# A change to a kernel

A Trainium2 kernel in Tile for eight cores. Each change is traced through the code before it is run; then its result is given, and at the end why.

## The inputs

From the reference program:

~~~python
kernel_name = 'mk_seq_postln_d2_jaxref_r8_4a9e5d'
~~~

The reference program's inputs, by name, type and shape, before any split over the cores:

~~~text
L0_attn_x: bfloat16 [2, 1024, 128]
L0_attn_Wq: bfloat16 [128, 128]
L0_attn_Wk: bfloat16 [128, 128]
L0_attn_Wv: bfloat16 [128, 128]
L0_ffn_router_w: bfloat16 [128, 8]
L0_ffn_w1: bfloat16 [8, 128, 512]
L0_ffn_b1: bfloat16 [8, 512]
L0_ffn_w2: bfloat16 [8, 512, 128]
L0_ffn_b2: bfloat16 [8, 128]
L1_attn_Wq: bfloat16 [128, 16, 64]
L1_attn_Wkv_down: bfloat16 [128, 32]
L1_attn_Wk_up: bfloat16 [32, 16, 64]
L1_attn_Wv_up: bfloat16 [32, 16, 64]
L1_attn_Wout: bfloat16 [16, 64, 128]
L1_ffn_gate_w: bfloat16 [8, 128]
L1_ffn_gate_b: bfloat16 [8]
L1_ffn_w1: bfloat16 [8, 512, 128]
L1_ffn_b1: bfloat16 [8, 512]
L1_ffn_w2: bfloat16 [8, 128, 512]
L1_ffn_b2: bfloat16 [8, 128]
~~~

## The kernel

This version passes the check below. Parts that the changes do not touch are left out, as marked.

~~~python
import numpy as np
import ml_dtypes
import concourse.bass as bass
from concourse import mybir
from concourse.masks import make_identity
BF = mybir.dt.bfloat16
HF = mybir.dt.float16
F32 = mybir.dt.float32
U32 = mybir.dt.uint32
ALU = mybir.AluOpType
ACTF = mybir.ActivationFunctionType
AX = mybir.AxisListType
GROUP = [list(range(8))]
P = 128
# ... lines 15 to 33 left out
def core_table():
    rows = []
    for c in range(8):
# ... lines 37 to 45 left out
        rows.append(np.concatenate([m1, w], axis=1))
    return np.concatenate(rows, axis=0).astype(ml_dtypes.bfloat16)
class Lazy:
    def __init__(self, tile, steps=(), cols=None):
        self.tile, self.steps, self.cols = tile, steps, cols
    def __getitem__(self, key):
        cols = None
        if self.cols is not None and not self.steps:
            ks = key if isinstance(key, tuple) else (key,)
            cols = 1
            for k, n in zip(list(ks)[1:] + [slice(None)] * (len(self.tile.shape) - len(ks)), self.tile.shape[1:]):
                cols *= len(range(*k.indices(n))) if isinstance(k, slice) else 1
        return Lazy(self.tile, self.steps + (("__getitem__", (key,), {}),), cols)
    def _step(self, name, args, kw):
        return Lazy(self.tile, self.steps + ((name, args, kw),), self.cols if name == "rearrange" else None)
    def rearrange(self, *args, **kw):
        return self._step("rearrange", args, kw)
    def get(self):
        v = self.tile.real
        for name, args, kw in self.steps:
# ... lines 66 to 73 stand in the diff
    def __init__(self, rec, name):
        self.rec, self.name = rec, name
    def __getattr__(self, method):
        return lambda *args, **kw: self.rec.add(self.name, method, args, kw)
class Op:
# ... lines 79 to 85 stand in the diff
        self.writer, self.readers = {}, {}
        for e in ("tensor", "scalar", "vector", "gpsimd", "sync"):
            setattr(self, e, Engine(self, e))
    @staticmethod
# ... lines 90 to 95 left out
    def size(a):
        if isinstance(a, Lazy):
            return a.cols or 0
        n = 1
        for d in a.shape[1:]:
            n *= d
        return n
    def cost(self, eng, method, outs, ins, kw):
        real = [a for a in outs + ins if not isinstance(a, Lazy)]
        n = max([self.size(a) for a in (ins if method in ("tensor_reduce", "bn_stats") else real)] or [0])
        if eng == "tensor":
            f32 = any(a.dtype == F32 for a in real)
            if method == "transpose":
                return 130.0 if f32 else 66.0
            n = self.size(ins[1])
            if f32:
                return 240.0
            if n < 64:
                return 26.0 if self.size(ins[0]) == P else 49.0
            return n * 0.514
        psum = any(isinstance(a, Lazy) for a in outs + ins)
        if eng == "scalar":
            extra = sum(93 for k in ("bias", "scale", "accum_out") if self.is_ap(kw.get(k)))
            return (51 if psum else 93) + 0.834 * n + extra
        if eng == "gpsimd":
            if method == "memset":
                return 28 + 0.84 * n
            return 123 + n * (0.83 if len(ins) < 2 else 5.0 if method == "tensor_scalar" else 1.85)
# ... lines 124 to 127 left out
        half = all(a.dtype in (BF, HF) for a in real if self.size(a) > 8)
        if method == "scalar_tensor_tensor":
            return 129 + 1.04 * n
        if method == "tensor_scalar":
            return (129 if len([a for a in ins if self.is_ap(a)]) > 1 else 70) + (0.26 if half and not psum else 1.04) * n
        if psum:
            f32 = any(a.tile.dt == F32 for a in outs + ins if isinstance(a, Lazy))
# ... lines 135 to 137 left out
    def add(self, eng, method, args, kw):
        outs = [kw[k] for k in ("out", "accum_out") if k in kw]
# ... lines 140 to 142 left out
        ins = [a for a in pos if self.is_ap(a)]
# ... lines 144 to 147 left out
        self.op(eng, fire, [self.key(a) for a in ins] + [a.tensor.name for a in self.also], [self.key(a) for a in outs], self.cost(eng, method, outs, ins, kw))
    def op(self, eng, fire, reads, writes, cost, lat=0.0):
        o = Op()
        o.n, o.eng, o.fire, o.cost, o.lat = len(self.ops), eng, fire, cost, lat
        o.deps, o.users, o.ready, o.start = {}, [], 0.0, None
        o.banks = {k for k in list(reads) + list(writes) if isinstance(k, Bank)}
        def after(p, raw):
            if p is not o:
                if p.eng != eng or p.lat:
                    d = p.lat + self.CROSS[p.eng]
                elif eng == "tensor" or not raw:
# ... lines 159 to 162 left out
        for k in reads:
            o.ready = max(o.ready, self.arrive.get(k, 0.0))
# ... lines 165 to 167 left out
            self.readers.setdefault(k, []).append(o)
        for k in writes:
# ... lines 170 to 172 left out
            for p in self.writer.get(k, []):
                after(p, False)
                if p.eng != eng:
                    same.append(p)
            self.writer[k] = [o]
            self.readers[k] = []
        for k in o.banks:
            k.left += 1
        self.ops.append(o)
    def schedule(self):
        ops = self.ops
        for o in ops:
            for p, d in o.deps.items():
                ops[p].users.append((o, d))
        for o in reversed(ops):
            o.prio = o.cost + max([u.prio + d for u, d in o.users] or [0.0])
            o.left = len(o.deps)
        free = {e: 0.0 for e in self.CROSS}
        slots = {t: [None] * n for t, n in self.SLOTS.items()}
        ready = {e: [o for o in ops if o.eng == e and not o.left] for e in free}
        order = []
        def slot_time(o):
            at, use = 0.0, {}
# ... lines 196 to 210 stand in the diff
            for e, queue in ready.items():
                for o in queue:
                    s = slot_time(o)
                    if s is None:
                        continue
                    at = max(free[e], o.ready, s[0])
                    k = (at, -o.prio)
# ... lines 218 to 225 stand in the diff
            if o.eng == "tensor" and at < 5000.0:
                o.cost *= 1.6
            free[o.eng] = at + o.cost
            for b in o.banks:
                b.left -= 1
                b.done = max(b.done, at + o.cost + self.CROSS[o.eng])
            for u, d in o.users:
                u.ready = max(u.ready, at + o.cost + d)
                u.left -= 1
                if not u.left:
                    ready[u.eng].append(u)
            order.append(o)
        return order
    def issue(self, order, pools, warm):
        busy, held = 0.0, {}
        for o in order:
            for b in o.banks:
                b.left += 1
        for o in order:
            gap = o.start - busy
            if o.eng == "tensor" and gap > 250:
                idle = [(b.done if b else 0.0, tag, i) for tag, n in self.SLOTS.items() for i in range(n)
                        for b in [held.get((tag, i))] if b is None or (b.left == 0 and b.done < busy + 60)]
                if idle:
                    _, tag, i = min(idle)
                    self.extra = getattr(self, "extra", 0) + 1
                    shape = [P, 2, 512] if tag == "S" else [P, 512]
                    ps = pools[tag].tile(shape, F32, name=f"warm_{self.extra}", tag=f"{tag}{i}")
# ... lines 254 to 261 stand in the diff
            o.fire()
class Direct:
    def __init__(self, nc):
        self.nc = nc
    def __getattr__(self, name):
        return getattr(self.nc, name)
    def op(self, eng, fire, *args):
        fire()
class Kernel:
# ... lines 271 to 295 stand in the diff
        self.nc.also = ()
    def _mm(self, out, lhsT, rhs, start, stop, skip):
        return self.nc.tensor.matmul(out, lhsT=lhsT, rhs=rhs, start=start, stop=stop, skip_group_check=skip)
    def warm(self, ps, n):
        for _ in range(n):
            self.real.tensor.matmul(ps, lhsT=self.zz[:, 0:P], rhs=self.zz[:, 0:P], start=True, stop=True)
    def copy(self, eng, out, in_):
        if eng == "a":
            self.nc.scalar.copy(out, in_)
        elif eng == "v":
# ... lines 306 to 308 left out
    def load(self):
        nc, ins, t = self.nc, self.ins, self.t
        nc = self.real
        def ld(out, in_, at=0.0):
            nc.sync.dma_start(out=out, in_=in_)
            self.nc.arrive[out.tensor.name] = max(self.nc.arrive.get(out.tensor.name, 0.0), 1000.0 * at)
        x = ins["L0_attn_x"]
        self.zz = t([P, 512], BF, "zz")
        nc.vector.memset(self.zz[:], 0.0)
        self.xk = [t([P, 4, P], BF, "xk") for _ in range(2)]
        xr = x[0].rearrange("(h p m) d -> h p m d", p=P, m=4)
        self.wqkv = [t([P, P], BF, "wqkv") for _ in range(3)]
        ld(out=self.xk[0][:], in_=xr[0], at=3.3)
        nc.scalar.dma_start(out=self.wqkv[0][:], in_=ins["L0_attn_Wq"][:, :])
        nc.scalar.dma_start(out=self.wqkv[1][:], in_=ins["L0_attn_Wk"][:, :])
        self.nc.arrive[self.wqkv[0].tensor.name], self.nc.arrive[self.wqkv[1].tensor.name] = 3000.0, 3700.0
        ld(out=self.xk[1][:], in_=xr[1], at=3.9)
# ... lines 326 to 331 left out
        ld(out=self.cc[:], in_=core[bass.ds(pid * P, P), :], at=4.4)
        self.m1, self.w3 = self.cc[:, 0:32], self.cc[:, 32:56]
        ld(out=self.wqkv[2][:], in_=ins["L0_attn_Wv"][:, :], at=4.9)
        self.b1p = [t([P, 512], BF, "b1p") for _ in range(2)]
        self.b2p = [t([P, P], BF, "b2p") for _ in range(2)]
# ... lines 337 to 340 left out
        ld(out=self.wq1[:], in_=ins["L1_attn_Wq"].rearrange("d h k -> d (h k)"), at=5.3)
        self.wkv1 = t([32, 2, P], BF, "wkv1")
        ld(out=self.wkv1[:, 0, :], in_=ins["L1_attn_Wk_up"].rearrange("c h k -> c (h k)"), at=5.9)
# ... lines 344 to 346 left out
        self.rw = t([P, 8], BF, "rw")
# ... lines 348 to 360 left out
        self.kvd = t([P, 32], BF, "kvd")
# ... lines 362 to 365 left out
        ld(out=self.w2s[:], in_=ins["L1_ffn_w2"][0], at=14.6)
        self.gw = t([8, P], BF, "gw")
        ld(out=self.gw[:], in_=ins["L1_ffn_gate_w"][:, :], at=14.7)
        self.gb = t([1, 8], BF, "gb")
        ld(out=self.gb[:], in_=ins["L1_ffn_gate_b"][:].unsqueeze(0), at=14.8)
        ld(out=self.b1p[1][0:8, :], in_=ins["L1_ffn_b1"][:, :], at=14.9)
        ld(out=self.b2p[1][0:8, :], in_=ins["L1_ffn_b2"][:, :], at=15.0)
    def consts(self):
        nc, t = self.nc, self.t
        self.real.scalar.preload_act_table_set("natural_log_exp_and_others")
# ... lines 376 to 378 left out
        self.ident = self.identb[:]
        self.identh = t([P, P], HF, "identh")
        make_identity(nc, self.identh[:])
        self.identf = t([P, P], F32, "identf")
        make_identity(nc, self.identf[:])
# ... lines 384 to 390 left out
        self.onesb = t([P, P], BF, "onesb")
        nc.vector.memset(self.onesb[:], 1.0)
# ... lines 393 to 396 left out
    def table(self):
# ... lines 398 to 403 left out
        for e in range(8):
            nc.vector.tensor_scalar(self.tbl[:, e, :], self.identh[:], float(e + 1), -1.0, op0=ALU.mult, op1=ALU.add)
    def consts2(self):
        nc, t = self.nc, self.t
        self.KT, self.V = [], []
        for tt in range(2):
            KT = [t([P, 4, P], HF, "KT") for _ in range(4)]
            for k in KT:
                nc.gpsimd.memset(k[:], 0.0)
            V = t([P, 4, 33], BF, "V")
# ... lines 414 to 425 stand in the diff
        nc.gpsimd.memset(self.owner[:], 1.0)
        for sign, base in ((1, 0), (-1, 63)):
            nc.gpsimd.affine_select(out=self.owner[:], in_=self.owner[:], pattern=[[sign, 512]], compare_op=ALU.is_ge, fill=0.0,
                                    base=base, channel_multiplier=-64 * sign)
        self.first = t([P, 8], HF, "first")
        nc.gpsimd.tensor_scalar(self.first[:], self.iota8[:], 0.5, None, op0=ALU.mult)
        self.rwf = t([P, 8], F32, "rwf")
        nc.gpsimd.tensor_copy(self.rwf[:], self.rw[:])
        self.upperh = t([P, P], HF, "upperh")
        nc.gpsimd.tensor_copy(self.upperh[:], self.upper)
        self.revh = t([P, P], HF, "revh")
# ... lines 437 to 443 stand in the diff
            o = 256 * h
            nc.tensor.transpose(pw[0:64, o:o + 128], self.wq1[:, k], self.ident)
            nc.tensor.transpose(pw[0:64, o + 128:o + 160], self.wkv1[:, 0, k], self.ident[0:32, 0:32])
# ... lines 447 to 458 stand in the diff
                self.mm(po[q:q + 32, 0:128], wt[:, h, 160:192], self.wo1[:, h, :])
        wvo = t([P, P], HF, "wvo")
        nc.scalar.copy(wvo[:], po[:, 0:128])
        yield
        self.wqk = t([P, 8, 64], HF, "wqkall")
        self.wvoall = t([P, 8, P], HF, "wvoall")
        self.allgather("aw", [(self.wqk, wqk[:]), (self.wvoall, wvo[:])])
# ... lines 466 to 470 left out
            r = slice(64 * s, 64 * s + 64)
            self.nc.gpsimd.tensor_copy(self.wv4[r], wvp[r, s])
    def ffn1_weights(self):
        nc, t = self.nc, self.t
# ... lines 475 to 500 stand in the diff
        yield
    def ffn1_send(self, after):
        self.allgather("w1", [(self.wall1, self.w1p[:])], [after])
        self.allgather("w2", [(self.wall2, self.w2p[:])], [after])
# ... lines 505 to 513 left out
    def allgather(self, stream, pairs, after=()):
        def fire():
            outs = [e[:] for e, _ in pairs]
            with self.tc.collective(replica_groups=GROUP, shared_outs=outs, sems=1, stream=stream) as cc:
                (recv,) = cc.sems
                for e, src in pairs:
                    cc.remote_dma_broadcast_einops(e[:], src, remote_sem=recv, repeat="R p f -> S p R f")
                cc.wait_inc(recv, 16 * len(pairs), acquire=outs)
        size = sum(8 * 2 * src.shape[0] * src.shape[1] for _, src in pairs)
        self.nc.op("gpsimd", fire, [src.tensor.name for _, src in pairs] + list(after), [e.tensor.name for e, _ in pairs], 300.0, 650.0 + size / 360.0)
    def ln_stats(self, z):
# ... lines 525 to 527 left out
        mv = t([P, 2], F32, "mv")
        nc.vector.bn_aggr(mv[:], st[:])
        return mv
    def ln_rstd(self, mv):
        nc = self.nc
        rs = self.t([P, 1], F32, "rs")
        nc.scalar.activation(rs[:], mv[:, 1:2], ACTF.Ln, bias=self.eps[:])
        nc.scalar.activation(rs[:], rs[:], ACTF.Exp, scale=-0.5)
        return rs
    def ln_apply(self, z, mv, rs, out):
        self.nc.vector.tensor_scalar(out, z[:], mv[:, 0:1], rs[:], op0=ALU.subtract, op1=ALU.mult)
    def g_lnroute(self, key, z, res):
        nc, t = self.nc, self.t
        wf, swn = self.router[key[0]]
        ps = self.psM()
        nc.tensor.transpose(ps[:, 0:P], z[:], self.identf[:])
# ... lines 544 to 548 left out
        mv = t([P, 2], F32, "mv")
        nc.vector.bn_aggr(mv[:], st[:])
        pl = self.psM()
        self.mm(pl[:, 0:8], zf[:], wf[:])
        yield
        rs = self.ln_rstd(mv)
        lg = t([P, 8], F32, "lg")
        nc.vector.scalar_tensor_tensor(lg[:], swn[:], mv[:, 0:1], pl[:, 0:8], op0=ALU.mult, op1=ALU.add)
        yield
        if key[0] == 1:
            nc.vector.scalar_tensor_tensor(lg[:], lg[:], rs[:], self.gbb[:], op0=ALU.mult, op1=ALU.add)
# ... lines 560 to 566 left out
        layer, tt = key
# ... lines 568 to 570 left out
        self.ln_apply(z, mv, rs, x16[:])
        x = t([P, P], F32, "x")
        nc.gpsimd.tensor_scalar(x[:], z[:], mv[:, 0:1], rs[:], op0=ALU.subtract, op1=ALU.mult)
        res.update(x=x, x16=x16, ix=ix)
        yield
        if layer == 0:
            nmx = t([P, 1], F32, "nmx")
            nc.vector.tensor_scalar(nmx[:], mx[:, 0:1], -1.0, rs[:], op0=ALU.mult, op1=ALU.mult)
            ex = t([P, 8], F32, "ex")
            es = t([P, 1], F32, "es")
            nc.scalar.activation(ex[:], lg[:], ACTF.Exp, bias=nmx[:], scale=rs[:], accum_out=es[:])
            nc.vector.reciprocal(self.gate[:, tt:tt + 1], es[:])
            yield
        pc = self.psM()
# ... lines 585 to 587 left out
        self.mm(pc[:, 0:8], self.ones[:], self.first[:], start=False, stop=True)
        own = t([P, 8], F32, "own")
        slot = t([P, 1], F32, "slot")
        nc.vector.scalar_tensor_tensor(own[:], pc[:, 0:8], 1.0, oh, op0=ALU.mult, op1=ALU.mult, accum_out=slot[:])
# ... lines 592 to 603 stand in the diff
        xd = [t([P, 256], HF, "xd") for _ in range(2)]
        for half in range(2):
            ps = self.psM()
            for k in (1, 0):
# ... lines 608 to 614 stand in the diff
        h = [t([P, 512], HF, "h") for _ in range(4)]
        for c in range(4):
            for e in range(8):
                self.mm(banks[c][:, 64 * e:64 * e + 64], self.w1c(layer, e, c), xd[e // 4][:, 64 * (e % 4):64 * (e % 4) + 64], start=False, stop=(e == 7), skip=True)
            if c % 2 == 0:
                nc.scalar.activation(h[c][:], banks[c], ACTF.Relu)
            else:
                nc.vector.tensor_scalar(h[c][:], banks[c], 0.0, None, op0=ALU.max)
        yield
        selT = [t([P, 4, P], HF, "selT") for _ in range(2)]
        for k in range(2):
            ps = self.psM(HF)
            for s in range(4):
                nc.tensor.transpose(ps[:, s * P:(s + 1) * P], sel[k][:, s * P:(s + 1) * P], self.identh[:])
            self.copy("va"[k], selT[k][:], ps[:, 0:512].rearrange("p (s n) -> p s n", s=4))
        Y = [t([P, 2, P], HF, "Y") for _ in range(2)]
        ps = [self.psM() for _ in range(2)]
# ... lines 632 to 641 left out
        for k in range(2):
            py = self.psM()
# ... lines 644 to 647 left out
    def masks(self, r):
# ... lines 649 to 651 left out
        r["dg"] = t([P, 8, P], HF, "dg", pool=self.wk)
        nc.vector.tensor_scalar(r["dg"][:], self.tbl[:], ixf[:], None, op0=ALU.is_equal)
        nc.vector.tensor_scalar(self.ohp[:, 0:8], self.iota8f[:], ixf[:], None, op0=ALU.is_equal)
    def g_ffn(self, key, r, bank, eng):
# ... lines 656 to 659 left out
        xm = [t([P, 4, P], HF, "xm", pool=self.wk) for _ in range(2)]
        for half in range(2):
            ps = bank()
            self.mm(ps, x16[:], dg[:, 4 * half:4 * half + 4, :].rearrange("p e n -> p (e n)"))
            self.copy(eng[half], xm[half][:], ps.rearrange("p (e n) -> p e n", e=4))
        po = self.psM(HF)
        nc.tensor.transpose(po[:, 0:P], self.ohp[:], self.identh[:])
        ohT = t([P, P], HF, "ohT")
        self.copy(eng[0], ohT[:], po[:, 0:P])
# ... lines 669 to 671 left out
        for k in range(2):
            p = bank()
# ... lines 674 to 678 left out
            hk = t([P, 2, P], HF, "hk", pool=self.wk)
            h.append(hk)
            src = p[:, 0:256].rearrange("p (c n) -> p c n", c=2)
            if eng[k] == "a":
                nc.scalar.activation(hk[:], src, ACTF.Relu)
# ... lines 684 to 686 left out
        Y = [t([P, 4, P], HF, "Yd", pool=self.wk) for _ in range(2)]
        ps = [bank(), bank()]
# ... lines 689 to 692 left out
        for half in range(2):
            for c in range(2):
                self.mm(ps[half], h[1][:, c, :], self.w2r(layer, half, 2 + c), start=False, stop=(c == 1))
            self.copy(eng[half], Y[half][:], ps[half].rearrange("p (e n) -> p e n", e=4))
        yield
        py = self.psM()
        self.mm(py[:, 0:P], ohT[:], self.b2p[layer][:], start=True, stop=False)
        for e in range(8):
            self.mm(py[:, 0:P], dg[:, e, :], Y[e // 4][:, e % 4, :], start=False, stop=(e == 7))
# ... lines 702 to 714 stand in the diff
        self.xT = [t([P, 4, P], BF, "xTk") for _ in range(2)]
# ... lines 716 to 731 stand in the diff
        xt(0)
        q(0)
        xt(1)
        pv = self.psM(BF)
        nc.tensor.transpose(pv[:, 0:P], self.wqkv[2][:], self.ident)
        self.wvT = t([P, P], BF, "wvT")
        nc.scalar.copy(self.wvT[:], pv[:, 0:P])
# ... lines 739 to 749 left out
    def scores0(self, tt):
        ps = self.psS()
        for h in range(tt + 1):
            last = h == tt
            if last:
                self.mm(ps[:, h, :], self.ident, self.pat[:, bass.ds(self.j3, 4), :].rearrange("p m k -> p (m k)"), start=True, stop=False)
            self.mm(ps[:, h, :], self.qT0[tt][:], self.xT[h][:].rearrange("d m p -> d (m p)"), start=not last, stop=True)
# ... lines 757 to 761 left out
    def exp0(self, tt, ps, nm):
        pr = self.t([P, 4 * tt + 4, P], HF, "pr")
        rsum = self.t([P, 1], F32, "rsum")
        self.nc.scalar.activation(pr[:].rearrange("p (h m) k -> p h (m k)", m=4), ps[:, 0:tt + 1, :], ACTF.Exp, bias=nm[:], accum_out=rsum[:])
        return pr, rsum
    def g_attn0(self, tt, out):
        nc, t = self.nc, self.t
# ... lines 769 to 775 stand in the diff
        for h in range(tt + 1):
            self.copy(("a", "va")[tt][h], pT[h][:], pts[h][:, 0:512].rearrange("p (m q) -> p m q", m=4))
        rinv = t([P, 1], F32, "rinv")
        nc.vector.reciprocal(rinv[:], rsum[:])
        yield
        py = self.psM()
# ... lines 782 to 784 left out
        nc.vector.scalar_tensor_tensor(z[:], py[:, 0:P], rinv[:], self.xk[tt][:, bass.ds(self.j, 1), :].rearrange("p o d -> p (o d)"), op0=ALU.mult, op1=ALU.add)
        yield
        yield from self.g_lnroute((0, tt), z, out)
    def pos_send(self):
        self.ev = self.t([P, 8, 16], HF, "ohall")
        self.allgather("pos", [(self.ev, self.oh[0][:].rearrange("p t e -> p (t e)"))])
    def g_positions(self):
        nc, t = self.nc, self.t
        E = []
        for k in range(3):
            w = t([P, 8, 16], HF, f"E{k}")
            nc.gpsimd.tensor_tensor(w[:], self.ev[:], self.w3[:, 8 * k:8 * k + 8].unsqueeze(2).to_broadcast([P, 8, 16]), op=ALU.mult)
            E.append(w)
        yield
        EA, EB, EC = E
        pp = self.psM()
# ... lines 801 to 804 left out
        self.mm(pp[:, 0:P], self.identh[:], flat(EB), start=False, stop=False, skip=True)
# ... lines 806 to 810 left out
        for tt in range(2):
            prod = t([P, 8, 8], F32, "prod")
            nc.vector.tensor_tensor(prod[:], o[:, :, tt, :], self.oh[0][:, tt, :].unsqueeze(1).to_broadcast([P, 8, 8]), op=ALU.mult)
            nc.vector.tensor_reduce(cnt[:, tt:tt + 1], prod[:], axis=AX.XY, op=ALU.add)
        self.sgate = t([P, 2], F32, "sgate")
        nc.vector.scalar_tensor_tensor(self.sgate[:], cnt[:], 255.5, self.gate[:], op0=ALU.is_lt, op1=ALU.mult)
        yield
    def g_finish0(self, tt, r):
        nc, t = self.nc, self.t
        z = t([P, P], F32, "z2")
        nc.vector.scalar_tensor_tensor(z[:], r["y"][:, 0:P], self.sgate[:, tt:tt + 1], r["x"][:], op0=ALU.mult, op1=ALU.add)
        mv = self.ln_stats(z)
# ... lines 823 to 828 stand in the diff
        nc.gpsimd.tensor_scalar(x2[:], z[:], mv[:, 0:1], rs[:], op0=ALU.subtract, op1=ALU.mult)
        r["x2"] = x2
        yield
        ps = self.psM(HF)
        nc.tensor.transpose(ps[:, 0:P], xh[:], self.identh[:])
# ... lines 834 to 848 stand in the diff
        nc.vector.tensor_copy(qT[:, :, ::-1, :], pq[:].rearrange("p (g c i) -> p g c i", g=4, c=4))
        r["qT"] = qT
        yield
        KT = self.KT[tt]
        own = every[:, bass.ds(self.b4, 4), :].rearrange("p r (m i) -> p m r i", m=4)
# ... lines 854 to 856 left out
    def values(self, tt):
        nc = self.nc
        pv = self.psM(HF)
# ... lines 860 to 866 stand in the diff
        q1 = qT[:, hp // 2].rearrange("p c i -> p (c i)")
# ... lines 868 to 884 stand in the diff
            nc.scalar.activation(pt[:], S[:], ACTF.Exp)
        return pt
# ... lines 887 to 893 stand in the diff
                self.mm(O[0:w, 33 * h:33 * h + 33], pt[:, q, col:col + w], V[:, m, :], start=(first and m == 0 and q == 0), stop=False, skip=True)
    def g_attn1(self, tt, r):
        nc, t = self.nc, self.t
# ... lines 897 to 899 left out
        for hp in range(8):
            if tt == 1:
                units.append((hp, 0, False, hp % 4 == 0))
            units.append((hp, tt, True, tt == 0 and hp % 4 == 0))
        n = len(units)
        late = []
        pt = self.scores1(units[0][0], units[0][1], qT, units[0][2])
        yield
        O = None
        for i, (hp, tk, diag, first) in enumerate(units):
            if i + 1 < n:
                u = units[i + 1]
                nxt = self.scores1(u[0], u[1], qT, u[2])
                if i == 0:
# ... lines 914 to 920 stand in the diff
                f()
            late = []
            if 2 * i + 2 == n or i + 1 == n:
                half = 0 if 2 * i + 2 == n else 1
                Ov = O[:, 0:264].rearrange("p (h c) -> p h c", c=33)
# ... lines 926 to 928 left out
                nc.vector.tensor_tensor(o[:], Ov[:, :, 0:32], rc.unsqueeze(2).to_broadcast([P, 8, 32]), op=ALU.mult)
                late.append(lambda o=o, half=half: self.turn1(o, pys, half))
            yield
# ... lines 932 to 938 stand in the diff
    def check1(self):
        nc, t = self.nc, self.t
        r = self.rall[:].rearrange("p t k h -> p (t k h)")
# ... lines 942 to 945 left out
        ps = self.psM()
# ... lines 947 to 952 left out
        every = t([32, 8, 48], HF, "okall")
        self.allgather("ok", [(every, row[:])])
        tot = t([1, 2], F32, "oktot")
        nc.vector.tensor_reduce(tot[:, 0:1], every[0:1, :, 0:32], axis=AX.XY, op=ALU.add)
        nc.vector.tensor_reduce(tot[:, 1:2], every[0:1, :, 32:48], axis=AX.XY, op=ALU.max)
        nc.vector.tensor_scalar(tot[:, 1:2], tot[:, 1:2], 64.5, None, op0=ALU.is_gt)
        self.bad = t([1, 1], mybir.dt.int32, "bad")
        nc.vector.scalar_tensor_tensor(self.bad[:], tot[:, 0:1], float(8 * 32 * P), tot[:, 1:2], op0=ALU.is_lt, op1=ALU.add)
    def safe1(self, tt, r):
# ... lines 962 to 964 left out
        for half in range(2):
            o = t([P, 8, 32], HF, "on")
            for h in range(8):
                hh = 8 * half + h
                S = self.psS()
                q1 = r["qT"][:, hh // 4].rearrange("p c i -> p (c i)")
                for k in range(tt + 1):
                    self.mm(S[:, k, :], q1, self.KT[k][hh % 4][:].rearrange("p m k -> p (m k)"), start=True, stop=(k < tt))
                for m in range(4):
                    self.mm(S[:, tt, m * P:(m + 1) * P], self.hide[:, m, :], self.identb[:], start=False, stop=(m == 3))
                nm = t([P, 1], F32, "nms", pool=self.wk)
                nc.vector.tensor_reduce(nm[:], S[:, 0:tt + 1, :], axis=AX.XY, op=ALU.max, negate=True)
                pr = t([P, nb, P], BF, f"prs{tt}", pool=self.wk)
# ... lines 978 to 984 stand in the diff
                    nc.vector.tensor_copy(pT[:], pt[:, 0:512].rearrange("p (m q) -> p m q", m=4))
                    for m in range(4):
                        self.mm(O[:, 0:33], pT[:, m, :], self.V[k][:, m, :], start=(k == 0 and m == 0), stop=(k == tt and m == 3))
                rc = t([P, 1], F32, "rcs", pool=self.wk)
                nc.vector.reciprocal(rc[:], O[:, 32:33])
                nc.vector.tensor_scalar(o[:, h, :], O[:, 0:32], rc[:], None, op0=ALU.mult)
            self.turn1(o, pys, half)
        r["late"], r["pys"] = [], pys
    def again(self, r):
        nc, t = self.nc, self.t
        self.hide = t([P, 4, P], BF, "hide")
        nc.vector.memset(self.hide[:], 0.0)
        for m in range(4):
            if m:
                nc.vector.memset(self.hide[:, m, P - 32 * m:P], NEG)
            nc.vector.tensor_scalar(self.hide[:, m, 96 - 32 * m:128 - 32 * m], self.m1, -1.0, -NEG, op0=ALU.add, op1=ALU.mult)
        self.table()
        def all_of(*gens):
            for g in gens:
                for _ in g:
                    pass
        for k in range(2):
            all_of(self.g_ffn((0, k), r[k], self.bankH, "av"), self.g_finish0(k, r[k]))
            self.values(k)
        for k in range(2):
            self.safe1(k, r[k])
            all_of(self.g_post1(k, r[k]), self.g_ffn((1, k), r[k], self.bankH, "av"), self.g_finish1(k, r[k]))
    def g_post1(self, tt, r):
# ... lines 1013 to 1016 left out
        py = self.psM()
# ... lines 1018 to 1020 left out
        nc.vector.tensor_tensor(z[:], py[:, 0:P], r["x2"][:], op=ALU.add)
        yield
        yield from self.g_lnroute((1, tt), z, r)
    def g_finish1(self, tt, r):
        nc, t = self.nc, self.t
        z = t([P, P], F32, "z4")
        nc.vector.tensor_tensor(z[:], r["y"][:, 0:P], r["x"][:], op=ALU.add)
        mv = self.ln_stats(z)
        yield
        rs = self.ln_rstd(mv)
        yield
        x4 = t([P, P], BF, "x4")
        self.ln_apply(z, mv, rs, x4[:])
        every = self.t([P, 8, P], BF, "outall")
        self.allgather(f"out{tt}", [(every, x4[:])])
        o = self.out.rearrange("b (t p r) d -> t p b (r d)", t=2, r=4)
        self.nc.op("sync", lambda: self.real.sync.dma_start(out=o[tt], in_=every[:].rearrange("p (b r) d -> p b (r d)", b=2)), [every.tensor.name], [f"out{tt}"], 2000.0)
        yield
    def run(self):
        t = self.t
        rec = self.nc = Recorder(self.real)
        self.load()
        self.consts()
        self.oh = [t([P, 2, 8], HF, "oh") for _ in range(2)]
        self.gate = t([P, 2], F32, "gate")
        self.rall = t([P, 2, 2, 8], F32, "rall")
        self.router = [None, None]
        self.consts2()
        self.attn0_prep()
        self.late_exp()
        self.v1()
        r = [{}, {}]
        def all_of(*gens):
# ... lines 1054 to 1064 stand in the diff
        all_of(self.ffn1_weights())
        self.ffn1_send(r[1]["lat"])
        for k in range(2):
            all_of(self.g_attn1(k, r[k]), self.g_post1(k, r[k]))
        all_of(self.g_slots(1, r))
        for k in range(2):
            all_of(self.g_finish1(k, r[k]))
        self.check1()
# ... lines 1073 to 1079 stand in the diff
            self.again(r)
def kernel(tc, ins, outs):
    with (
# ... lines 1083 to 1089 stand in the diff
~~~

## The check

Each version is built for the chip and then run in the instruction-level simulator with its race detector on. The run must end, and the outputs must be finite and agree with the reference within bounds. A version can fail by a data race, a semaphore race, a deadlock, NaN or inf, wrong values, a read of memory that it has not written, or a refusal by the build. The simulator fills memory that was never written with NaN and refuses most reads of bytes that still belong to an earlier tile. Tile gives a tile its slot at its first write; tiles of one tag take their slots in the order in which the code first writes them, while other ready work may be reordered; a deadlock over slots is found when the kernel is built.

## Change 1, to the kernel above

~~~diff
--- before.py
+++ after.py
@@ -66,8 +66,8 @@
             v = v[args[0]] if name == "__getitem__" else getattr(v, name)(*args, **kw)
         return v
 class Bank(Lazy):
-    def __init__(self, pool, tag, shape, dt, name):
-        self.pool, self.tag, self.shape, self.dt, self.name = pool, tag, shape, dt, name
+    def __init__(self, tag, shape, dt, name, strict):
+        self.tag, self.shape, self.dt, self.name, self.strict = tag, shape, dt, name, strict
         self.real, self.slot, self.left, self.done = None, None, 0, 0.0
         Lazy.__init__(self, self, (), 1)
 class Engine:
@@ -79,7 +79,7 @@
     __slots__ = ("eng", "fire", "cost", "lat", "deps", "users", "banks", "prio", "left", "ready", "start", "n")
 class Recorder:
     CROSS = {"tensor": 190.0, "scalar": 150.0, "vector": 150.0, "gpsimd": 150.0, "sync": 0.0}
-    SLOTS = {"S": 2, "h": 2, "m": 2}
+    SLOTS = {"S": 3, "m": 2}
     def __init__(self, nc):
         self.nc = nc
         self.ops, self.arrive = [], {}
@@ -196,15 +196,16 @@
             for b in o.banks:
                 if b.slot is None:
                     best = None
-                    for i, old in enumerate(slots[b.tag]):
-                        if (b.tag, i) in use.values():
-                            continue
-                        t = 0.0 if old is None else (old.done if old.left == 0 else None)
-                        if t is not None and (best is None or t < best[0]):
-                            best = (t, i)
+                    for tag in ("S",) if b.tag == "S" else ("m",) if b.strict else ("m", "S"):
+                        for i, old in enumerate(slots[tag]):
+                            if (tag, i) in use.values():
+                                continue
+                            t = 0.0 if old is None else (old.done if old.left == 0 else None)
+                            if t is not None and (best is None or t < best[0] - (250.0 if tag != best[1] else 0.0)):
+                                best = (t, tag, i)
                     if best is None:
                         return None
-                    at, use[b] = max(at, best[0]), (b.tag, best[1])
+                    at, use[b] = max(at, best[0]), best[1:]
             return at, use
         while len(order) < len(ops):
             pick = None
@@ -218,8 +219,20 @@
                     if pick is None or k < pick[0]:
                         pick = (k, o, s[1])
             (at, _), o, use = pick
+            best = 1.0
+            for p in ready[o.eng]:
+                if p is o or p.ready >= at + o.cost:
+                    continue
+                s = slot_time(p)
+                if s is None:
+                    continue
+                a = max(free[o.eng], p.ready, s[0])
+                gain = max(at + o.prio, at + o.cost + p.prio) - max(a + p.prio, a + p.cost + o.prio)
+                if gain > best:
+                    best, pick = gain, ((a, 0), p, s[1])
+            (at, _), o, use = pick
             for b, (tag, i) in use.items():
-                b.slot = i
+                b.slot = (tag, i)
                 slots[tag][i] = b
             ready[o.eng].remove(o)
             o.start = at
@@ -254,8 +267,12 @@
                     warm(ps[:, 0, 0:P] if tag == "S" else ps[:, 0:P], int(0.6 * gap / 66))
             for b in o.banks:
                 if b.real is None:
-                    b.real = b.pool.tile(b.shape, b.dt, name=b.name, tag=f"{b.tag}{b.slot}")
-                    held[b.tag, b.slot] = b
+                    tag, i = b.slot
+                    if tag == b.tag:
+                        b.real = pools[tag].tile(b.shape, b.dt, name=b.name, tag=f"{tag}{i}")
+                    else:
+                        b.real = pools[tag].tile([P, 2, b.shape[1]], b.dt, name=b.name, tag=f"{tag}{i}")[:, 0, :]
+                    held[b.slot] = b
                 b.left -= 1
             if o.eng == "tensor":
                 busy = o.start + o.cost
@@ -271,25 +288,23 @@
     def __init__(self, tc, ins, outs, pools):
         self.real = tc.nc
         self.tc, self.nc, self.ins, self.out = tc, tc.nc, ins, outs[0]
-        self.sb, self.wk, self.pS, self.pH, self.pM = pools
+        self.sb, self.wk, pS, pM = pools
+        self.pools = {"S": pS, "m": pM}
         self.n = 0
     def t(self, shape, dt=BF, name="t", pool=None):
         self.n += 1
         return (pool or self.sb).tile(shape, dt, name=f"{name}_{self.n}", tag=name if pool else f"{name}_{self.n}")
-    def bank(self, tag, cols, dt):
+    def bank(self, tag, cols, dt, strict=False):
         self.n += 1
         k = 1 if dt == F32 else 2
         shape = [P, 2, 512 * k] if tag == "S" else [P, cols * k]
-        pool = {"S": self.pS, "h": self.pH, "m": self.pM}[tag]
         if isinstance(self.nc, Direct):
-            return pool.tile(shape, dt, name=f"ps{tag}_{self.n}", tag=f"{tag}{self.n % 2}")
-        return Bank(pool, tag, shape, dt, f"ps{tag}_{self.n}")
+            return self.pools[tag].tile(shape, dt, name=f"ps{tag}_{self.n}", tag=f"{tag}{self.n % 2}")
+        return Bank(tag, shape, dt, f"ps{tag}_{self.n}", strict)
     def psS(self, dt=F32):
         return self.bank("S", 1024, dt)
-    def psH(self, dt=F32):
-        return self.bank("h", 512, dt)
-    def psM(self, dt=F32):
-        return self.bank("m", 512, dt)
+    def psM(self, dt=F32, strict=False):
+        return self.bank("m", 512, dt, strict)
     def mm(self, out, lhsT, rhs, start=True, stop=True, skip=False, after=()):
         self.nc.also = after
         self._mm(out, lhsT, rhs, start, stop, skip)
@@ -414,12 +429,6 @@
             nc.gpsimd.memset(V[:], 1.0)
             self.KT.append(KT)
             self.V.append(V)
-        self.pt = []
-        for k in range(4):
-            pt = t([P, 2, 512], BF, "PT")
-            nc.gpsimd.memset(pt[:, :, 288:416], 0.0)
-            self.pt.append(pt)
-        self.npt = 0
         self.slots = t([P, 512], HF, "slots")
         nc.gpsimd.iota(self.slots[:], pattern=[[1, 512]], base=0, channel_multiplier=0, allow_small_or_imprecise_dtypes=True)
         self.owner = t([P, 512], HF, "owner")
@@ -437,7 +446,7 @@
         nc.gpsimd.tensor_copy(self.revh[:], self.rev)
     def attn1_weights(self):
         nc, t = self.nc, self.t
-        pw = self.psS(BF)[:, 0, :]
+        pw = self.psM(BF)
         wt = t([64, 2, 192], HF, "wt")
         for h in range(2):
             k = slice(64 * h, 64 * h + 64)
@@ -447,12 +456,12 @@
             nc.tensor.transpose(pw[0:64, o + 160:o + 192], self.wkv1[:, 1, k], self.ident[0:32, 0:32])
         nc.scalar.copy(wt[:], pw[0:64, 0:512].rearrange("p (h f) -> p h f", h=2)[:, :, 0:192])
         yield
-        pk = self.psS()[:, 0, :]
+        pk = self.psM()
         for h in range(2):
             self.mm(pk[:, 32 * h:32 * h + 32], wt[:, h, 0:128], wt[:, h, 128:160])
         wqk = t([P, 64], HF, "wqk")
         nc.scalar.mul(wqk[:], pk[:, 0:64], 0.125)
-        po = self.psS()[:, 0, :]
+        po = self.psM()
         for d in range(2):
             for h in range(2):
                 q = 64 * d + 32 * h
@@ -475,26 +484,26 @@
         self.wall1 = t([P, 8, 512], BF, "wall1")
         self.wall2 = t([P, 8, 512], BF, "wall2")
         self.w1p = t([P, 512], BF, "w1p")
-        p1 = self.psH(BF)
+        p1 = self.psM(BF)
         for c in range(4):
             nc.tensor.transpose(p1[:, c * P:(c + 1) * P], self.w1s[:, c, :], self.ident)
         nc.vector.tensor_copy(self.w1p[:], p1[:, 0:512])
         yield
         self.w2p = t([P, 512], BF, "w2p")
-        p2 = self.psH(BF)
+        p2 = self.psM(BF)
         w2v = self.w2s[:].rearrange("d (p c) -> d c p", c=4)
         for c in range(4):
             nc.tensor.transpose(p2[:, c * P:(c + 1) * P], w2v[:, c, :], self.ident)
         nc.vector.tensor_copy(self.w2p[:], p2[:, 0:512])
         yield
-        pg = self.psH(BF)
+        pg = self.psM(BF)
         nc.tensor.transpose(pg[:, 0:8], self.gw[:], self.ident[0:8, 0:8])
         gwf = t([P, 8], F32, "gwf")
         nc.vector.tensor_copy(gwf[:], pg[:, 0:8])
         gwb = t([P, 8], BF, "gwb")
         nc.vector.tensor_copy(gwb[:], gwf[:])
-        self.router[1] = self.router_sums(gwb[:], gwf)
-        pb = self.psH()
+        self.router[1] = gwf, self.minus_sums(gwb[:], 8)
+        pb = self.psM()
         self.mm(pb[:, 0:8], self.onesb[0:1, :], self.gb[:])
         self.gbb = t([P, 8], F32, "gbb")
         nc.vector.tensor_copy(self.gbb[:], pb[:, 0:8])
@@ -592,12 +601,12 @@
         res["sel"] = t([P, 512], HF, "sel")
         nc.vector.tensor_scalar(res["sel"][:], self.slots[:], slot[:], None, op0=ALU.is_equal)
         yield
-    def router_sums(self, w, wf):
-        ps = self.psH()
-        self.mm(ps[:, 0:8], self.onesb[:], w)
-        swn = self.t([P, 8], F32, "swn")
-        self.nc.vector.tensor_scalar(swn[:], ps[:, 0:8], -1.0, None, op0=ALU.mult)
-        return wf, swn
+    def minus_sums(self, w, n):
+        ps = self.psM()
+        self.mm(ps[:, 0:n], self.onesb[:], w)
+        swn = self.t([P, n], F32, "swn")
+        self.nc.vector.tensor_scalar(swn[:], ps[:, 0:n], -1.0, None, op0=ALU.mult)
+        return swn
     def g_slots(self, layer, r):
         nc, t = self.nc, self.t
         sel = [q["sel"] for q in r]
@@ -608,7 +617,7 @@
                 self.mm(ps[:, 0:256], r[k]["x16"][:], sel[k][:, 256 * half:256 * half + 256], start=(k == 1), stop=(k == 0))
             self.copy("av"[half], xd[half][:], ps[:, 0:256])
         yield
-        banks = [self.bankH(), self.bankS(), self.bankH(), self.bankS()]
+        banks = [self.bankH() for _ in range(4)]
         b1 = self.b1p[layer][:].rearrange("e (p c) -> e c p", c=4)
         for c in range(4):
             self.mm(banks[c], b1[:, c, :], self.owner[:], start=True, stop=False, skip=True, after=[sel[1][:]])
@@ -702,13 +711,11 @@
         r["y"] = py
         yield
     def bankH(self):
-        return self.psH()[:]
-    def bankS(self):
-        return self.psS()[:, 0, :]
+        return self.psM()[:]
     def attn0_prep(self):
         nc, t = self.nc, self.t
         sc = 1.0 / np.sqrt(128.0)
-        pa = self.psH()
+        pa = self.psM()
         self.mm(pa[:, 0:P], self.wqkv[0][:], self.wqkv[1][:])
         self.A = t([P, P], HF, "A")
         nc.scalar.mul(self.A[:], pa[:, 0:P], sc)
@@ -716,16 +723,16 @@
         self.qT0 = [t([P, P], HF, "qT0") for _ in range(2)]
         self.v0 = [t([P, 4, P], HF, "v0") for _ in range(2)]
         def xt(h):
-            px = self.psS(BF)
+            px = self.psM(BF)
             for m in range(4):
-                nc.tensor.transpose(px[:, 0, m * P:(m + 1) * P], self.xk[h][:, m, :], self.ident)
-            nc.vector.tensor_copy(self.xT[h][:], px[:, 0, 0:512].rearrange("p (m q) -> p m q", m=4))
+                nc.tensor.transpose(px[:, m * P:(m + 1) * P], self.xk[h][:, m, :], self.ident)
+            nc.vector.tensor_copy(self.xT[h][:], px[:, 0:512].rearrange("p (m q) -> p m q", m=4))
         def q(h):
-            pq = self.psH()
+            pq = self.psM()
             self.mm(pq[:, 0:P], self.A[:], self.xT[h][:, bass.ds(self.j, 1), :].rearrange("d o i -> d (o i)"))
             nc.scalar.copy(self.qT0[h][:], pq[:, 0:P])
         def v(h):
-            pv = self.psH()
+            pv = self.psM()
             for m in range(4):
                 self.mm(pv[:, m * P:(m + 1) * P], self.xT[h][:, m, :], self.wvT[:])
             self.copy("av"[h], self.v0[h][:], pv[:].rearrange("p (m d) -> p m d", m=4))
@@ -769,7 +776,7 @@
         nb = 4 * (tt + 1)
         pr, rsum = self.e0[tt]
         pT = [t([P, 4, P], HF, "pT") for _ in range(tt + 1)]
-        pts = [self.psH(HF) for _ in range(tt + 1)]
+        pts = [self.psM(HF) for _ in range(tt + 1)]
         for m in range(nb):
             nc.tensor.transpose(pts[m // 4][:, (m % 4) * P:(m % 4 + 1) * P], pr[:, m, :], self.identh[:])
         yield
@@ -823,6 +830,24 @@
         yield
         rs = self.ln_rstd(mv)
         yield
+        ps = self.psM()
+        nc.tensor.transpose(ps[:, 0:P], z[:], self.identf[:])
+        zT = t([P, P], HF, "z2T")
+        nc.vector.tensor_copy(zT[:], ps[:, 0:P])
+        pz = self.psM()
+        self.mm(pz[:, 0:32], zT[:], self.kvd[:])
+        zl = t([P, 32], HF, "zl")
+        nc.vector.scalar_tensor_tensor(zl[:], self.kvs[:], mv[:, 0:1], pz[:, 0:32], op0=ALU.mult, op1=ALU.add)
+        D = t([P, P], HF, "rsd")
+        nc.vector.tensor_scalar(D[:], self.identh[:], rs[:], None, op0=ALU.mult)
+        pl = self.psM()
+        self.mm(pl[0:32, 0:P], zl[:], D[:])
+        lt = t([32, P], HF, "lat")
+        nc.vector.tensor_copy(lt[:], pl[0:32, 0:P])
+        every = t([32, 8, P], HF, "latall")
+        self.allgather(f"lat{tt}", [(every, lt[:])])
+        r["lat"] = every.tensor.name
+        yield
         xh = t([P, P], HF, "x2h")
         self.ln_apply(z, mv, rs, xh[:])
         x2 = t([P, P], F32, "x2")
@@ -834,15 +859,7 @@
         xT = t([P, P], HF, "xT")
         nc.vector.tensor_copy(xT[:], ps[:, 0:P])
         yield
-        pl = self.psM()
-        self.mm(pl[0:32, 0:P], self.kvd[:], xT[:])
-        lt = t([32, P], HF, "lat")
-        nc.vector.tensor_copy(lt[:], pl[0:32, 0:P])
-        every = t([32, 8, P], HF, "latall")
-        self.allgather(f"lat{tt}", [(every, lt[:])])
-        r["lat"] = every.tensor.name
-        yield
-        pq = self.psH()
+        pq = self.psM()
         for g in range(4):
             self.mm(pq[:, g * P:(g + 1) * P], self.wqk[:, 2 * g:2 * g + 2, :].rearrange("p r f -> p (r f)"), xT[:])
         qT = t([P, 4, 4, 32], HF, "qT1")
@@ -860,7 +877,7 @@
         for m in range(4):
             nc.tensor.transpose(pv[:, P * m:P * m + P], self.KT[tt][0][:, m, :], self.identh[:])
         nc.vector.tensor_copy(self.V[tt][:, :, 0:32], pv[:, 0:512].rearrange("p (m c) -> p m c", m=4)[:, :, 0:32])
-    SEG = (0, 128, 224, 320)
+    SEG = (0, 128, 224, 288)
     def scores1(self, hp, tk, qT, diag):
         nc = self.nc
         KT = self.KT[tk]
@@ -868,17 +885,15 @@
         S = self.psS()
         for m in range(4):
             w = P - 32 * m if diag else P
-            col = (self.SEG[m] if m < 3 else 288) if diag else P * m
+            col = self.SEG[m] if diag else P * m
             for q in range(2):
                 self.mm(S[:, q, col:col + w], KT[(2 * hp + q) % 4][:, m, :], q1[:, 0:w])
         if diag:
-            pt = self.pt[self.npt % 4]
-            self.npt += 1
-            nc.scalar.activation(pt[:, :, 0:288], S[:, :, 0:288], ACTF.Exp)
-            nc.scalar.activation(pt[:, :, 320:352], S[:, :, 288:320], ACTF.Exp)
+            pt = self.t([P, 2, 320], BF, "PT", pool=self.wk)
+            nc.scalar.activation(pt[:], S[:, :, 0:320], ACTF.Exp)
             mk = self.m1.unsqueeze(1).unsqueeze(1).to_broadcast([P, 2, 2, 32])
             for v in (pt[:, :, 96:288].rearrange("p h (s w) -> p h s w", w=96)[:, :, :, 0:32],
-                      pt[:, :, 256:384].rearrange("p h (s w) -> p h s w", w=64)[:, :, :, 0:32]):
+                      pt[:, :, 256:320].rearrange("p h (s w) -> p h s w", w=32)):
                 nc.vector.tensor_tensor(v, v, mk, op=ALU.mult)
         else:
             pt = self.t([P, 2, 512], BF, "PB", pool=self.wk)
@@ -887,7 +902,7 @@
     def pv1(self, hp, tk, pt, O, diag, first):
         V = self.V[tk]
         for m in range(4):
-            w = (P, 96, 96, 96)[m] if diag else P
+            w = P - 32 * m if diag else P
             col = self.SEG[m] if diag else P * m
             for q in range(2):
                 h = (2 * hp + q) % 8
@@ -914,7 +929,7 @@
                     self.values(tt)
                 yield
             if first:
-                O = self.psM()
+                O = self.psM(strict=True)
             self.pv1(hp, tk, pt, O, diag, first)
             pt = nxt
             for f in late:
@@ -932,7 +947,7 @@
         r["late"], r["pys"] = late, pys
     def turn1(self, o, pys, half):
         nc = self.nc
-        po = self.psH(HF)
+        po = self.psM(HF)
         for s in range(2):
             nc.tensor.transpose(po[:, s * P:(s + 1) * P], o[:, 4 * s:4 * s + 4, :].rearrange("p h c -> p (h c)"), self.revh[:])
         nc.vector.tensor_copy(pys[:, half], po[:, 0:256].rearrange("p (s q) -> p s q", s=2))
@@ -978,7 +993,7 @@
                 nc.scalar.activation(pr[:].rearrange("p (h m) k -> p h (m k)", m=4), S[:, 0:tt + 1, :], ACTF.Exp, bias=nm[:])
                 O = self.psM()
                 for k in range(tt + 1):
-                    pt = self.psH(BF)
+                    pt = self.psM(BF)
                     pT = t([P, 4, P], BF, "pTs", pool=self.wk)
                     for m in range(4):
                         nc.tensor.transpose(pt[:, m * P:(m + 1) * P], pr[:, 4 * k + m, :], self.ident)
@@ -1054,11 +1069,12 @@
             for g in gens:
                 for _ in g:
                     pass
-        self.router[0] = self.router_sums(self.rw[:], self.rwf)
+        self.router[0] = self.rwf, self.minus_sums(self.rw[:], 8)
         all_of(self.g_attn0(0, r[0]), self.g_attn0(1, r[1]), self.attn1_weights())
         self.attn1_weights2()
         self.pos_send()
         all_of(self.g_positions())
+        self.kvs = self.minus_sums(self.kvd[:], 32)
         all_of(self.g_slots(0, r))
         for k in range(2):
             all_of(self.g_finish0(k, r[k]))
@@ -1073,7 +1089,7 @@
         order = rec.schedule()
         E = mybir.EngineType
         with self.tc.manual_schedule(engines={E.PE, E.Activation, E.DVE, E.Pool}):
-            rec.issue(order, {"S": self.pS, "h": self.pH, "m": self.pM}, self.warm)
+            rec.issue(order, self.pools, self.warm)
         self.nc = Direct(self.real)
         bad = self.real.values_load(self.bad[:], min_val=0, max_val=2)
         with self.tc.If(bad > 0):
@@ -1083,7 +1099,6 @@
         tc.sbuf_pool(name="sbuf", bufs=1) as sb,
         tc.sbuf_pool(name="work", bufs=4) as wk,
         tc.psum_pool(name="pS", bufs=1) as pS,
-        tc.psum_pool(name="pH", bufs=1) as pH,
         tc.psum_pool(name="pM", bufs=1) as pM,
     ):
-        Kernel(tc, ins, outs, (sb, wk, pS, pH, pM)).run()
+        Kernel(tc, ins, outs, (sb, wk, pS, pM)).run()
~~~

### Trace

**Step 1. The hunks in order.**
- `Bank` drops `pool` and gains `strict`.
- `SLOTS` becomes `{"S": 3, "m": 2}`.
- `slot_time` lets a non-strict "m" bank take an "S" slot.
- `schedule` gains a second pass that may pick another ready op `p` of the same engine. `b.slot` becomes `(tag, i)`.
- `issue` builds either a native tile or `[P, 2, b.shape[1]]` sliced `[:, 0, :]`.
- `Kernel` holds `self.pools`, `psH` is gone and `psM` takes `strict`.
- The four fixed `self.pt` tiles are removed. `PT` is now `[P,2,320]` from `wk`.
- `attn1_weights`, `ffn1_weights`, `g_slots`, `attn0_prep`, `g_attn0`, `turn1` and `safe1` move to `psM`.
- `router_sums` becomes `minus_sums(w, n)`.
- `g_finish0` forms the latent from `z` instead of `xT`.
- `SEG`, the mask views and the widths in `pv1` change. `O` is strict.
- `run` adds `self.kvs`. The pool `pH` is removed.

**Step 2. Does PSUM fit?** S tags S0..S2 hold `[P,2,512]` F32 or `[P,2,1024]` 16-bit, 4096 B each: 12288 B. m0 and m1 hold 2048 B each: 4096 B. The sum is 16384 B, exactly the 16 KiB per partition. A borrowed S slot is `[P,2,512]` F32 or `[P,2,1024]` BF/HF, also 4096 B, and index 0 is one whole bank, so no matmul output crosses a bank. `warm` uses the same shapes for the two tags.

**Step 3. Is the slot bookkeeping consistent?** `best=(t, tag, i)`; the comparison reads `best[1]`, the tag; `best[1:]` is `(tag,i)`; `use.values()` is tested with `(tag, i)`. `for b, (tag, i) in use.items()` stores `b.slot=(tag,i)` and `slots[tag][i]=b`. In `issue`, `held[b.slot]` has the same key form as `held.get((tag, i))`. A slot is taken only when `old.left == 0`, so every op of its former bank is already in `order`. A borrowed `b.real` is a 2-D view; `Lazy.get` applies `v[...]` or `rearrange`, both legal on it.

**Step 4. Can the second pick break dependencies?** `p` comes from `ready[o.eng]`, where `left` is 0, and `s[1]` is its own slot map. `(at, _), o, use = pick` rebinds all three. A ready op has all predecessors in `order`, so the order stays topological.

**Step 5. Could slots run out in `schedule`?** Five slots exist. `g_slots` can hold four for `banks`, leaving one for the two `xd` banks. Half 0 needs x16 and sel of k=1, then k=0; it ends with a copy and frees the fifth slot for half 1. Could they open before `sel[0]` exists, starving the tt=0 route? Both `after=[sel[1][:]]` and the k=1 first matmul wait for tile 1, which is recorded second; tile 0 would have to be later. That is not forced by a printed edge, but it is the unlikely order. Inside `g_attn0`, three `pts` banks can be open, each ending in its own copy. `O` only takes m slots; its matmuls need scores in S slots, which end in an exp. A borrower of an S slot ends without needing `O`, as far as printed.

**Step 6. Diagonal columns.** Widths are 128, 96, 64, 32; `SEG` is 0, 128, 224, 288. Segments end at 128, 224, 288, 320, contiguous. The exp reads `S[:, :, 0:320]` and both q write all of it: no unwritten PSUM. Masked blocks must be the last 32 of each: 96, 192, 256, 288. `pt[:, :, 96:288]` with w=96 gives 96 and 192; `pt[:, :, 256:320]` with w=32 gives 256 and 288. Each view is `[P,2,2,32]`, like `mk`.

**Step 7. Narrow `pv1` outputs.** m=2 writes `O[0:64]`, m=3 `O[0:32]`, where 96 rows were padded with zeros. Is the accumulation sound? The one `start` is at m=0, q=0 of the first unit with w=128, so it clears the bits of all four quadrants. For every head, m=0 writes all 128 partitions first and sets its 33 columns; later m add on quadrants whose bits are set. The Trainium skill's PSUM page gives exactly this rule. Widths are whole quadrants, so no inactive partition matters. The removed memset of columns 288:416 has no reader left.

**Step 8. `PT` rotation.** Formerly the recorder saw reuse through one tensor name; now four `wk` slots rotate, with names made by `t`. Could exp number 5 precede pv number 1 and block? Tile orders the reuse, so no race. A cycle forms if PE places scores that wait on the blocked exp's S bank ahead of pv 1. The exp costs 51+0.834·640 = 585 ns a unit. PE needs about eight short score matmuls and eight of 26–49 ns, so pv normally follows promptly and three S slots bound the run-ahead. The exact schedule cannot be formed from the printed lines; this stays a residual deadlock risk. The wait for tile 1's latent is where it would bite.

**Step 9. The new latent.** `ps` receives z.T in F32 through `identf`; `zT` is HF `[d,n]`. `pz[n,c]` = Σ z·kvd. `kvs` = −Σ_d kvd, equal on all partitions through `onesb`. `zl` = kvs·mean + pz = Σ(z−mean)·kvd. `D`=diag(rs), so `pl[c,n]` = zl[n,c]·rs[n]: the former value. Each VectorE instruction has at most one PSUM tensor input. `kvs` is recorded before `g_finish0`; `kvd` is loaded. `onesb` with `kvd` is BF on both sides. Rounding z, zl and rs to fp16 is of the size xT had. `r["lat"]` is set before `ffn1_send`.

**Step 10. Fallback path under `Direct`.** Tags are `m{n%2}`, one slot each. In `safe1`, O has n=a, the first `pt` a+1, `pT` a+2, the second `pt` a+3: the same parity as a+1, never O's. In `g_ffn`, `[bank(), bank()]` have consecutive n. `r["y"]` is read at the top of `g_finish0`, before the new banks. In the new block each bank is drained before the next is written. No cycle shows in printed lines.

**Step 11. Remaining moves.** `pw` writes 0:192 of each 256-column half and reads `[:, :, 0:192]`. `px` loses its middle index in both writes and the read. SBUF gives back 8192 B and gains 5120 B for PT plus small tiles.

**Step 12. Weighing.** No certain fault was found. The riskiest new access is the exp into rotating `PT` tiles, unmodelled by the recorder; `pt = self.t([P, 2, 320], BF, "PT", pool=self.wk)` leaves its ordering to Tile, so a fault there would be a build-time deadlock. Slot starvation in `g_slots` ranks next. The forecast is a pass, with deadlock as the main alternative.

Verdict before the run: it passes the check (chance of passing: 73 in 100).

### Result

The version deadlocked.

~~~text
concourse.bass_interp.DeadlockException: Deadlock detected!
Tile PT_264_412 (needed by I-1040, InstActivation from kernel.py::147) is waiting for a slot of tag 'PT' of pool 'work' (bufs=4); all of that tag's slots are held by PT_221_387, PT_223_388, PT_227_389, PT_231_391.
Tile psS_267_1055 (needed by I-1056, InstMatmult from kernel.py::147) is waiting for a slot of tag 'S1' of pool 'pS' (bufs=1); all of that tag's slots are held by psS_263_1026.
If the tiles on a line above must be live at the same time, raise bufs= for their tag or give some of them another tag.
Core 0, ins I-1054, InstActivation from kernel.py::147 deadlocked waiting for instruction I-1040, InstActivation from kernel.py::147 to start in instruction I-1054
Core 0, ins I-1057, InstTensorTensor from kernel.py::147 deadlocked waiting for instruction I-1040, InstActivation from kernel.py::147 to complete in instruction I-1057
Core 0, ins I-1061, InstMatmult from kernel.py::147 deadlocked waiting for instruction I-1
~~~

## Trying a fix

Step 8 names it: the exp I-1040 finds PT's four slots taken, while I-1056 waits for S1 behind psS_263, likely ahead of the freeing pv; the message is cut. `schedule` counts no `wk` slots. Each unit needs its own, PB's too; the fallback's tags lend them cheaply.

~~~diff
--- before.py
+++ after.py
@@ -890,5 +890,5 @@
                 self.mm(S[:, q, col:col + w], KT[(2 * hp + q) % 4][:, m, :], q1[:, 0:w])
         if diag:
-            pt = self.t([P, 2, 320], BF, "PT", pool=self.wk)
+            pt = self.t([P, 2, 320], BF, ("PT", "prs1", "pTs", "Yd")[2 * tk + hp // 4], pool=self.wk)
             nc.scalar.activation(pt[:], S[:, :, 0:320], ACTF.Exp)
             mk = self.m1.unsqueeze(1).unsqueeze(1).to_broadcast([P, 2, 2, 32])
@@ -897,5 +897,5 @@
                 nc.vector.tensor_tensor(v, v, mk, op=ALU.mult)
         else:
-            pt = self.t([P, 2, 512], BF, "PB", pool=self.wk)
+            pt = self.t([P, 2, 512], BF, ("PB", "dg")[hp // 4], pool=self.wk)
             nc.scalar.activation(pt[:], S[:], ACTF.Exp)
         return pt
~~~

The sixteen diagonal tiles spread over four tags and the eight PB tiles over two, four to each, so no exp waits for a pv to free a slot. The recorded order stays as it was. `pTs` and `Yd` grow from 1024 to 1280 B, 2048 B in all; `prs1` likely and `dg` certainly hold 2048 B already. The fallback's tiles come after the scheduled part. What remains is SBUF room or a value fault that the deadlock hid; a pass is likelier. Chance of passing: 80 in 100.

The patched version passed the check.

The pass bears out that the shared slots were the fault; the patched version was not run on a chip. It cures it: each of the 16 PT and eight PB tiles has its own slot, with no order added, for 2048 B. The PB hunk was not tested alone, and `prs1`'s width rests on a left-out line. Own slots are one cure and not a need: the scheduler could instead model the reuse, as it did with the four fixed `self.pt` tiles. Apart from this deadlock, `self.again(r)` has a flaw that change 1 did not bring: layer 1's `res.update(x=x, x16=x16, ix=ix)` has replaced layer 0's `x`, which `g_finish0` reads there again.

## Why change 1 failed

The deciding rule is that an order fixed under `manual_schedule` must respect every slot limit that Tile enforces. `op` derives the dependencies of SBUF tiles from names through `self.readers` and `self.writer`, and `SLOTS` counts only PSUM slots. Before the change, `pt = self.pt[self.npt % 4]` repeated a name, so each reuse waited for its earlier readers in that model. Fresh names from a rotating tag lost that edge.

On a chip. The build stops while the instructions are being ordered, so no program exists and nothing reaches a chip.

The trace in hindsight. Step 8 asked the right question and closed it wrongly. It claimed that "three S slots bound the run-ahead". An S slot is free to the scheduler once its exp is done (`old.left == 0`), whereas a `PT` lives until `pv1` reads it, so S slots put no limit on live `PT` tiles.

It also did not add up the PE side. Its 26–49 ns for the second eight matmuls is right, but it gave no figure for the score matmuls. By `cost`, the score matmuls take about 66, 49, 33 and 26, twice, near 348. The `pv1` ones take 26 and three times 49, twice, 346. That is about 694 per diagonal unit against 585 for its exp, so "pv normally follows promptly" had no support. The lost edge, which Step 8 itself noted, could be read before the run from the removed `self.pt[self.npt % 4]` set beside the name keys in `op`.

Step 12 named this deadlock as the main alternative, but gave it too little weight. Step 5's starvation worry in `g_slots` concerns lines that the patched version keeps, and that version passed.

To carry over. When a kernel with its own scheduler swaps fixed, reused tiles for fresh tiles of a rotating pool, check that the scheduler still models the reuse, or that each live tile has its own slot. A limit on another buffer counts only if that buffer is held until the last read of this one.
